# A change to a kernel

A Trainium2 kernel in raw Bass. Each change is traced through the code before it is run; then its result is given, and at the end why.

## The inputs

From the reference program:

~~~python
kernel_name = 'mk_decoder_postln_d1_seqx_r8_5c6ec9'
~~~

The reference program's inputs, by name, type and shape:

~~~text
x: float32 [16, 64, 256]
ctx_1024: float32 [16, 64, 128]
L0_attn_Wq: float32 [256, 256]
L0_attn_Wk: float32 [256, 256]
L0_attn_Wv: float32 [256, 256]
L0_attn_Wo: float32 [256, 256]
L0_attn_Wbeta: float32 [256, 16]
L0_attn_ln_w: float32 [16, 16]
L0_attn_ln_b: float32 [16, 16]
L0_attn_Wg1: float32 [256, 16]
L0_attn_Wg2: float32 [16, 256]
L0_attn_norm_w: float32 [256]
L0_xattn_Wq: float32 [256, 2048]
L0_xattn_Wk: float32 [128, 2048]
L0_xattn_Wv: float32 [128, 2048]
L0_xattn_Wo: float32 [2048, 256]
L0_xattn_gq: float32 [128]
L0_xattn_gk: float32 [128]
L0_ffn_w_gate_up: float32 [1408, 256]
L0_ffn_w_down: float32 [256, 704]
~~~

## The kernel

This version passes the check below. Parts that the changes do not touch are left out, as marked.

~~~python
from contextlib import ExitStack
import concourse.bass as bass
from concourse import mybir
F32 = mybir.dt.float32
BF16 = mybir.dt.bfloat16
ALU = mybir.AluOpType
ACT = mybir.ActivationFunctionType
AX = mybir.AxisListType
P = 128
B, T, D = 16, 64, 256
H, DH, C = 16, 16, 16
NCH = T // C
KT = D // P
XH, XD, CD = 16, 128, 128
FF = 704
NT = B * T // P
CW = KT * B * C
G = KT * B
NW1 = 2 * FF // P
NK2 = (FF + P - 1) // P
FFL = FF - (NK2 - 1) * P
FP = FF // 2
ROUND = 12582912.0
TTT_EPS, RMS_EPS, LN_EPS, Q_EPS = 1e-6, 1e-5, 1e-5, 1e-8
# ... lines 25 to 33 stand in the diff
    with stack:
        slab_words = 53200
        stack.enter_context(nc.sbuf_tensor("slab", [P, slab_words], F32))
        base = nc.sbuf_base - slab_words * 4
        cursor = [0]
        at_of = {}
        def place(name, words, dtype=F32, parts=P, over=None):
            n = words if dtype == F32 else words * 2
            if over:
                at_of[name] = at_of[over]
                return nc.alloc_sbuf_tensor_at(name, [parts, n], dtype, offset=base + at_of[over] * 4)
            at_of[name] = cursor[0]
            t = nc.alloc_sbuf_tensor_at(name, [parts, n], dtype, offset=base + cursor[0] * 4)
            cursor[0] += (words + 7) // 8 * 8
            assert cursor[0] <= slab_words, (name, cursor[0])
            return t
# ... lines 50 to 54 left out
        eps_t = place("eps_t", 8)
# ... lines 56 to 69 left out
        cursor[0] = kt_at
# ... lines 71 to 76 left out
        cursor[0] = kt_at + 6 * XH * P
# ... lines 78 to 80 left out
        cursor[0] = after_kt - BANK
        krow0 = place("krow0", BANK)
        assert cursor[0] == after_kt
        ak = place("ak", G * (C + 32), over="ctx2")
        ttt_at = cursor[0]
        kq = place("kq", NCH * G * 2 * C)
        xn = place("xn", NT * D, over="kq")
        xwk = place("xwk", XH * XD)
        ctxt = place("ctxt", B * T)
# ... lines 90 to 97 stand in the diff
        negeta = place("negeta", NCH * G)
        wR, bR, w2R = (place(n, KT * 32) for n in ("wR", "bR", "w2R"))
        nwc = place("nwc", KT * 32)
        chain_at = cursor[0]
        kR = place("kR", NCH * CW)
# ... lines 103 to 114 left out
        cursor[0] = chain_at
        khR, sq, gwx, xh = (place(n, w) for n, w in (("khR", CW), ("sq", CW), ("gwx", 2 * CW), ("xh", CW)))
        gw, gx = gwx[:, 0:CW], gwx[:, CW:2 * CW]
        dd = place("dd", CW, over="khR")
        uR = place("uR", CW, over="sq")
        us_ = place("us_", CW, over="gwx")
        ub = place("ub", 2 * CW)
        st = place("st", 2 * CW)
        sup = place("sup", CW)
        m12 = place("m12", 2 * G)
        m1, m2 = m12[:, 0:G], m12[:, G:2 * G]
        vs, sdc, rs, rn = (place(n, G) for n in ("vs", "sdc", "rs", "rn"))
        qhR, osq, oR = (place(n, CW) for n in ("qhR", "osq", "oR"))
        ovs, osd, ors = (place(n, G) for n in ("ovs", "osd", "ors"))
        cursor[0] = max(cursor[0], prelim_end)
        kb = place("kb", 2 * CW)
        wsc = place("wsc", 16)
        winv = place("winv", 16)
        ksq = place("ksq", 2 * BANK)
        cursor[0] = at_of["wR"]
# ... lines 135 to 141 stand in the diff
                     ("sx", 8 * 3), ("sh", 16), ("qf", D), ("yd", D), ("x3", 2 * D)):
            late[n] = place(n, w)
        xq = place("xq", D // 2, BF16)
# ... lines 145 to 148 left out
        cursor[0] = at_of["kq"] + NT * D
        x1t = place("x1t", 2 * KT * P)
        qtok = place("qtok", 2 * BANK)
# ... lines 152 to 165 stand in the diff
        kroot = nc.dram_tensor("kroot", [2, B // 2, XH, T], F32).ap()
        kscale = nc.dram_tensor("kscale", [B, XH * T], F32).ap()
        sems = {}
        def sem(name):
            if name not in sems:
                sems[name] = stack.enter_context(nc.semaphore(name))
            return sems[name]
        def groups(ap, w):
            return ap.rearrange("p (g w) -> p g w", w=w)
        def spread(ap, n, w):
            return ap.rearrange("p (g o) -> p g o", o=1).broadcast_to([P, n, w])
        def per_feature(ap):
# ... lines 178 to 183 stand in the diff
        jobs = []
        def job(kind, *key, by):
            jobs.append((kind, key, by))
# ... lines 187 to 192 left out
        for half in range(2):
            job("beta", half, by="act")
        for hh in range(KT):
# ... lines 196 to 226 left out
        def turn_emptied(kind, i, n=0):
            at = turn_of[(kind, i, n)]
# ... lines 229 to 241 left out
        def _(sp):
            def load(dst, src, name):
                sp.dma_start(dst, src).then_inc(sem("ld_" + name), 16)
            def load_x():
                flat = x.rearrange("b t d -> (b t) d")
                for half in range(2):
                    load(xn[:, half * 4 * D:(half + 1) * 4 * D].rearrange("p (i d) -> p i d", d=D),
                         flat[half * 512:(half + 1) * 512, :].rearrange("(i p) d -> p i d", p=P), "x")
# ... lines 250 to 253 left out
            for t, v in ((wR, ln_w.rearrange("h e -> (h e)")), (bR, ln_b.rearrange("h e -> (h e)"))):
                for j in range(4):
                    src = v.rearrange("(o a j w) -> o j a w", o=1, j=4, w=32)[:, j]
# ... lines 257 to 268 left out
            def roots_to_rows(half):
                sp.wait_ge(sem("k_rooted"), half + 1)
                krow = (krow0, krow1)[half]
                for odd in range(2):
                    at = 64 * half + 32 * odd
                    sp.dma_start(kroot[half].rearrange("b (r o) t -> o r b t", o=2)[odd],
                                 krow[at:at + XH // 2, :].rearrange("p (b t) -> p b t", t=T)).then_inc(sem("k_rows_out"), 16)
                sp.wait_ge(sem("k_rows_out"), 32 * (half + 1))
                sp.dma_start(kinv[:, half * T:(half + 1) * T], kroot[half].rearrange("b h t -> (b h) t")).then_inc(sem("k_roots_in"), 16)
            def scales_out(half):
                sp.wait_ge(sem("k_inverted"), half + 1)
                sp.dma_start(kscale[half * B // 2:(half + 1) * B // 2, :].rearrange("b (h t) -> (b h) t", t=T),
                             kinv[:, half * T:(half + 1) * T]).then_inc(sem("k_scales_out"), 16)
            def scale_rows(i):
                sp.wait_ge(sem("k_scales_out"), 16 * (i // 4 + 1))
                if i >= 2:
                    sp.wait_ge(sem("s_read"), i - 1)
# ... lines 286 to 301 stand in the diff
            for i in range(NT + 3):
                if i >= 3:
                    t = i - 3
                    sp.wait_ge(sem("x3_ready"), t + 1)
                    sp.dma_start(o[t * P:(t + 1) * P, :], x3[:, (t % 2) * D:(t % 2 + 1) * D]).then_inc(sem("stored%d" % (t % 2)), 16)
                if i + 2 < NT:
                    scale_rows(i + 2)
            sp.wait_ge(sem("stored0"), 16 * (NT // 2))
            sp.wait_ge(sem("stored1"), 16 * (NT // 2))
        @block.tensor
        def _(pe):
            mm = nc.tensor.matmul
# ... lines 314 to 320 left out
            def done(ins):
# ... lines 322 to 356 left out
            pe.wait_ge(sem("ld_ctx"), 32)
# ... lines 358 to 377 left out
            for n in range(4):
                k, part = n // 2, n % 2
# ... lines 380 to 408 left out
            def key_sum(n):
# ... lines 410 to 412 left out
                at = 31 - h // 2
                mm(bank(5)[rows, :], onehot[:, at:at + 32], ksq[:, (n % 2) * BANK:(n % 2 + 1) * BANK],
                   start=h < 2, stop=h >= XH - 2).then_inc(sem("k_summed"), 1)
            def key_unit(n):
                if n == 0:
                    pe.wait_ge(sem("ld_xwk"), 16)
                if n < NKU:
                    half, h = n // XH, n % XH
                    if n >= 2:
                        pe.wait_ge(sem("key_emptied"), n - 1)
                    mm(bank(6 + n % 2), xwk[:, h * XD:(h + 1) * XD], ctxt[:, half * BANK:(half + 1) * BANK], start=True, stop=True)\
                        .then_inc(sem("key_done"), 1)
                if n >= 2 and n % 2 == 0:
                    key_sum(n - 2)
                    key_sum(n - 1)
            def tiles(h):
# ... lines 429 to 443 stand in the diff
                for g, j, part in tiles(h):
                    col = (c * G + g) * 2 * C
                    last = mm(ps[part, g * GW:g * GW + 2 * C], st[part, g * 32:(g + 1) * 32],
                              kq[part, col:col + 2 * C], start=g % (BANK // GW) == 0, stop=False, skip_group_check=True)
                last.then_inc(sem("kh_done"), 1)
# ... lines 449 to 455 stand in the diff
                              ak[part, g * (C + 32):g * (C + 32) + w],
# ... lines 457 to 479 stand in the diff
                    wait(turn_emptied(*turns[at - 2][:3]))
                return 6 + at % 2
            def turn_done(ins):
                ins.then_inc(sem("turn_done"), 1)
            def q_quarter(i, qn):
# ... lines 485 to 497 stand in the diff
                if n >= 2:
                    pe.wait_ge(sem("tp_evac"), n - 1)
# ... lines 500 to 506 left out
            def p_transpose(i):
                pe.wait_ge(sem("p_ready"), i + 1)
                for n in range(2):
                    bk = open_tp("pt", i, n)
                    for t in range(4):
                        col = (i % 2) * XH * T + (n * 4 + t) * P
                        last = nc.tensor.transpose(bank(bk, P, t * P), pr[:, col:col + P], ident[:, :])
                    last.then_inc(sem("tp_done"), 1)
            def scores(i):
                pe.wait_ge(sem("tp_evac"), tp_of[("qt", i, 3)] + 1)
                if i >= 1:
                    pe.wait_ge(sem("s_read"), i)
                for h in range(XH):
                    for b2 in range(2):
                        last = mm(ps[b2 * T:(b2 + 1) * T, 4 * BANK + h * T:4 * BANK + (h + 1) * T],
                                  qt[:, h * P + b2 * T:h * P + (b2 + 1) * T],
                                  kt[:, (i * XH + h) * P + b2 * T:(i * XH + h) * P + (b2 + 1) * T], start=True, stop=True)
                last.then_inc(sem("sc_done"), 1)
            def context_sum(i, n):
# ... lines 526 to 531 stand in the diff
                turn_done(mm(bank(bk), ctx2[rows, b * CD:(b + 1) * CD],
                             pt[rows, :].rearrange("p (h q) -> p h q", q=P)[:, :, b2 * T:(b2 + 1) * T], start=True, stop=True))
# ... lines 534 to 549 left out
            def gate_up(i, pieces):
                pe.wait_ge(sem("tp_evac"), tp_of[("xqt", i, 0)] + 1)
                for n in pieces:
                    bk = open_turn("gu", i, n)
                    col = (n % 2) * FF + (n // 2) * FP
# ... lines 555 to 558 left out
            def h_transpose(i):
                pe.wait_ge(sem("hq_ready"), i + 1)
# ... lines 561 to 584 left out
                last.then_inc(sem("tp_done"), 1)
            pe.wait_ge(sem("o_feat"), NCH)
# ... lines 587 to 593 stand in the diff
                if last3:
                    ffn_down(i - 3)
# ... lines 596 to 635 left out
        def _(act):
            A = nc.scalar.activation
# ... lines 638 to 661 left out
            A(sd[:, :], ss[:, :], ACT.Sqrt, bias=eps_t[:, 0:1], scale=1.0).then_inc(sem("k_root"), 1)
# ... lines 663 to 665 left out
            for half in range(2):
                bk = job_at("beta", half)
                A(bgt[:, half * BANK:(half + 1) * BANK], bank(bk), ACT.Copy).then_inc(sem("bg_copied"), 1)
# ... lines 669 to 682 left out
            for n in range(3):
                bk = job_at("s1", n)
                w = min(BANK, NW1 * P - n * BANK)
                emptied(A(s1[:, n * BANK:n * BANK + w], bank(bk, w), ACT.Copy))
            for n in range(4):
                bk = job_at("w1t", n)
                k, part = n // 2, n % 2
                lo, hi = (0, 6) if part == 0 else (6, NW1)
# ... lines 691 to 697 stand in the diff
                      ACT.Copy, scale=mask_of(h)).then_inc(sem("kb_ready"), 1)
            act.wait_ge(sem("masks"), 2)
            act.wait_ge(sem("k_feat"), 1)
            k_blocks(0)
# ... lines 702 to 714 left out
            for k in range(KT):
                A(wo[:, k * D:(k + 1) * D], wo[:, k * D:(k + 1) * D], ACT.Copy, scale=nwc[:, k:k + 1]).then_inc(sem("wo_scaled"), 1)
            A(gks[:, 1:2], gks[:, 0:1], ACT.Copy, scale=gqs[:, 0:1]).then_inc(sem("gains"), 1)
            act.wait_ge(sem("gains"), 1)
            act.wait_ge(sem("consts"), 2)
            def key_roots(half):
                act.wait_ge(sem("k_summed"), (half + 1) * XH)
# ... lines 722 to 724 left out
            def key_unit(n):
                if n < NKU:
                    half, h = n // XH, n % XH
                    act.wait_ge(sem("key_done"), n + 1)
                    if n >= 2:
                        act.wait_ge(sem("k_summed"), n - 1)
                    A(ksq[:, (n % 2) * BANK:(n % 2 + 1) * BANK], bank(6 + n % 2), ACT.Square).then_inc(sem("k_squared"), 1)
                    if n == XH + 12:
                        act.wait_ge(sem("k_rows_out"), 32)
                    o = kt[:, :].rearrange("p (i h t) -> p h i t", h=XH, t=P)[:, h, half * 4:half * 4 + 4]
# ... lines 735 to 760 stand in the diff
                return 6 + at % 2
            def freed(ins):
                ins.then_inc(sem("turn_act"), 1)
            def q_quarter(i, qn):
                n = 4 * i + qn
# ... lines 766 to 768 left out
                if n >= 2:
                    j, m = (i, qn - 2) if qn >= 2 else (i - 1, qn + 2)
                    act.wait_ge(sem("tp_done"), tp_of[("qt", j, m)] + 1)
# ... lines 772 to 776 left out
                A(qtok[:, (n % 2) * BANK:(n % 2 + 1) * BANK], bank(n % 2), ACT.Copy).then_inc(sem("q_evac"), 1)
            def tp_out(kind, i, n=0):
                at = tp_of[(kind, i, n)]
                src = bank(2 + at % 2)
                act.wait_ge(sem("tp_done"), at + 1)
# ... lines 782 to 798 left out
            def context_out(i, n):
                b2, odd = n // 2, n % 2
# ... lines 801 to 849 left out
        def _(dve):
            V = nc.vector
            steps = [0]
            def step(ins):
                steps[0] += 1
                ins.then_inc(sem("dve_step"), 1)
                dve.wait_ge(sem("dve_step"), steps[0])
# ... lines 857 to 863 left out
            def weights_scale(name):
                src, n, w, q, at = ffn_weights[name]
# ... lines 866 to 869 left out
            def weights_rounded(name):
                src, n, w, q, at = ffn_weights[name]
# ... lines 872 to 898 left out
            V.tensor_reduce(ss[:, :], groups(tmp1[:, :], DH), AX.X, ALU.add).then_inc(sem("k_sumsq"), 1)
# ... lines 900 to 912 left out
            V.transpose(sgR[:, 0:B * T], tmp1[:, 0:B * T]).then_inc(sem("tmp_free"), 1)
# ... lines 914 to 918 left out
            V.tensor_tensor(pR[:, :], kR[:, :], pR[:, :], ALU.subtract).then_inc(sem("kv_rows"), 1)
            weights_scale("w2")
            dve.wait_ge(sem("prep_act"), emptied_by(index_of[("q", (1, 1))])[1])
            V.transpose(qbR[:, :], kq_g[:, 1]).then_inc(sem("q_rows"), 1)
            dve.wait_ge(sem("prep_act"), emptied_by(index_of[("gate", (1, 1))])[1])
            V.transpose(sgR[:, :], tmp1[:, :]).then_inc(sem("g_rows"), 1)
            weights_rounded("w2")
            ak_g = groups(ak[:, :], C + 32)
            def kb_rows(c):
                dve.wait_ge(sem("kb_ready"), 2 * (c + 1))
                if c == 0:
                    dve.wait_ge(sem("job_done"), index_of[("ctxt", (1,))] + 1)
                if c >= 1:
# ... lines 932 to 985 stand in the diff
                dve.wait_ge(sem("mg_done"), 2 * c + h + 1)
                V.transpose(half_of(qhR, h, C), half_bank(h, C, 2 * C)).then_inc(sem("qh_read"), 1)
                if c < NCH - 1:
                    own = slice(h * CW, (h + 1) * CW)
                    dve.wait_ge(sem("qh_read"), 2 * c + h + 1)
                    if c == 0:
                        V.transpose(groups(st[:, own], 32), half_bank(h, 2 * C, GW)).then_inc(sem("s_ready"), 1)
                    else:
# ... lines 994 to 1013 stand in the diff
                ins = V.transpose(o, oR[:, :])
                ins.then_inc(sem("o_feat"), 1)
            def key_scales(half):
# ... lines 1017 to 1049 stand in the diff
            def turn(kind, i, n=0):
                at = turn_of[(kind, i, n)]
                dve.wait_ge(sem("turn_done"), at + 1)
                return 6 + at % 2
# ... lines 1054 to 1064 left out
            def quantise(dst, src, scale_to):
                step(V.tensor_reduce(am[:, 0:1], src, AX.X, ALU.max, apply_absolute_value=True))
                step(V.tensor_scalar(scale_to, am[:, 0:1], 1.0 / 127.0, Q_EPS, ALU.mult, ALU.max))
                step(V.reciprocal(inv[:, 0:1], scale_to))
                step(V.tensor_scalar(dst[0], src, inv[:, 0:1], ROUND, ALU.mult, ALU.add))
                return V.tensor_scalar(dst[1], dst[0], ROUND, None, ALU.subtract)
            def sh_of(t):
                return sh[:, 8 * (t % 2):8 * (t % 2) + 1]
            def x3_out(t):
                step(V.scalar_tensor_tensor(out=rr[:, :], in0=yd[:, :], scalar=sh_of(t), in1=x2[:, (t % 3) * D:(t % 3 + 1) * D],
                                            op0=ALU.mult, op1=ALU.add))
                norm_stats(rr[:, :])
                if t >= 2:
                    dve.wait_ge(sem("stored%d" % (t % 2)), 16 * (t // 2))
                norm_apply(x3[:, (t % 2) * D:(t % 2 + 1) * D], rr[:, :]).then_inc(sem("x3_ready"), 1)
                dve.wait_ge(sem("x3_ready"), t + 1)
            dve.wait_ge(sem("ld_x"), 64)
            for i, cur, prev, last2, last3, nxt, nxt2 in pipeline():
                if last3:
                    bk = turn("down", i - 3)
                    freed(V.tensor_tensor(yd[:, :], bank(bk, D), s2[:, :], ALU.mult), "down", i - 3)
                    if i != NT + 1:
                        x3_out(i - 3)
                if nxt2:
                    bk = turn("wo", i + 2)
                    freed(V.tensor_tensor(rr[:, :], bank(bk, D), xn[:, (i + 2) * D:(i + 3) * D], ALU.add), "wo", i + 2)
                    norm_stats(rr[:, :])
                if last2:
                    t = i - 2
                    sc = sx[:, 8 * (t % 3):8 * (t % 3) + 1]
                    for n in range(2):
                        bk = turn("gu", t, 2 * n)
                        V.tensor_tensor(gs[:, n * FP:(n + 1) * FP], bank(bk, FP), s1[:, n * FP:(n + 1) * FP], ALU.mult).then_inc(sem("turn_dve"), 1)
                        bk = turn("gu", t, 2 * n + 1)
                        V.tensor_tensor(us[:, n * FP:(n + 1) * FP], bank(bk, FP), s1[:, FF + n * FP:FF + (n + 1) * FP], ALU.mult).then_inc(sem("turn_dve"), 1)
# ... lines 1100 to 1106 stand in the diff
                if cur:
                    z = pr[:, (i % 2) * XH * T:(i % 2 + 1) * XH * T]
                    s = ps[:, 4 * BANK:6 * BANK]
# ... lines 1110 to 1115 left out
                    step(V.tensor_reduce(mx[:, :], groups(z, T), AX.X, ALU.max))
                    V.tensor_tensor(groups(z, T), groups(z, T), spread(mx[:, :], XH, T), ALU.subtract).then_inc(sem("s_shifted"), 1)
                    if i == 0:
                        dve.wait_ge(sem("s_shifted"), 1)
# ... lines 1120 to 1126 stand in the diff
                    dve.wait_ge(sem("e_ready"), i + 1)
                    step(V.tensor_reduce(sm[:, :], groups(z, T), AX.X, ALU.add))
                    V.reciprocal(rsm[:, :], sm[:, :]).then_inc(sem("rsm_ready"), 1)
                    if i == 0:
                        dve.wait_ge(sem("rsm_ready"), 1)
                        V.tensor_tensor(groups(z, T), groups(z, T), spread(rsm[:, :], XH, T), ALU.mult).then_inc(sem("p_ready"), 1)
                if prev:
# ... lines 1134 to 1141 left out
                    quantise((qf[:, :], xq[:, :]), xo, sx[:, 8 * (t % 3):8 * (t % 3) + 1]).then_inc(sem("xq_ready"), 1)
        @block.gpsimd
        def _(pool):
            GP = nc.gpsimd
            steps = [0]
            def step(ins):
                steps[0] += 1
                ins.then_inc(sem("pool_step"), 1)
                pool.wait_ge(sem("pool_step"), steps[0])
            GP.memset(wg2[:, :], 0.0).then_inc(sem("wg2_zero"), 1)
# ... lines 1152 to 1172 left out
            GP.memset(onehot[:, 31:32], 1.0).then_inc(sem("mask_parts"), 1)
# ... lines 1174 to 1182 left out
            def p_rows(c):
                own = slice(c * CW, (c + 1) * CW)
                step(GP.tensor_tensor(chunk4(pR[:, own]), chunk4(pR[:, own]), per_feature(bR[:, :]), ALU.add))
                GP.tensor_tensor(chunk4(pR[:, own]), chunk4(pR[:, own]), per_feature(wR[:, :]), ALU.mult).then_inc(sem("p_rows"), 1)
# ... lines 1187 to 1196 left out
            for c in range(NCH):
                own = slice(c * CW, (c + 1) * CW)
                GP.tensor_tensor(chunk4(qbR[:, own]), chunk4(qbR[:, own]), per_feature(bR[:, :]), ALU.add).then_inc(sem("q_bias"), 1)
# ... lines 1200 to 1220 stand in the diff
                pool.wait_ge(sem("var_ready"), norms[0])
                step(GP.tensor_scalar(rstd[:, 1:2], mv[:, 1:2], LN_EPS, None, ALU.add))
                GP.tensor_tensor(rstd[:, 0:1], rstd[:, 1:2], mhalf[:, 0:1], ALU.pow).then_inc(sem("rstd_ready"), 1)
            pool.wait_ge(sem("o_feat"), NCH)
            for i, cur, prev, last2, last3, nxt, nxt2 in pipeline():
                if last3:
                    inverse_root()
                if cur:
# ... lines 1229 to 1231 left out
                    GP.tensor_tensor(rq[:, :], rq[:, :], mhalf[:, :], ALU.pow).then_inc(sem("rq_ready"), 1)
                if nxt2:
                    inverse_root()
                if cur and i > 0:
                    pool.wait_ge(sem("rq_ready"), i + 1)
                    pool.wait_ge(sem("s_shifted"), i + 1)
                    GP.tensor_tensor(groups(z, T), groups(z, T), spread(rq[:, :], XH, T), ALU.mult).then_inc(sem("z_ready"), 1)
                    pool.wait_ge(sem("rsm_ready"), i + 1)
                    GP.tensor_tensor(groups(z, T), groups(z, T), spread(rsm[:, :], XH, T), ALU.mult).then_inc(sem("p_ready"), 1)
# ... lines 1241 to 1246 left out
def kernel(**inputs):
# ... lines 1248 to 1253 left out
    for name in _INS:
        a = _np.ascontiguousarray(inputs[name])
        arrays[f"in_{name}_dram"] = a
        args.append(nc.dram_tensor(f"in_{name}_dram", a.shape, _mybir.dt.from_np(a.dtype), kind="ExternalInput").ap())
    for i, (shape, dtype) in enumerate(_OUTS):
        dt = _mybir.dt.from_np(_np.dtype(dtype))
        args.append(nc.dram_tensor(f"out_{i}_dram", shape, dt, kind="ExternalOutput").ap())
# ... lines 1261 to 1264 left out
~~~

## The check

Each version is built for the chip and then run in the instruction-level simulator with its race detector on. The run must end, and the outputs must be finite and agree with the reference within bounds. A version can fail by a data race, a semaphore race, a deadlock, NaN or inf, wrong values, a read of memory that it has not written, or a refusal by the build. The simulator fills memory that was never written with NaN and refuses most reads of bytes that still belong to an earlier tile.

## Change 1, to the kernel above

~~~diff
--- before.py
+++ after.py
@@ -25,9 +25,7 @@
 BANK = 512
 GW = 2 * C + 32
 NKU = 2 * XH
-KEY_UNITS = [range(0, 9), range(9, 17), range(17, 25), range(25, NKU + 1)]
-FIRST_UNITS = [3, 2, 2, 2]
-EARLY_UNITS = [7, 7, 7, 8]
+KEY_PLACES = [(2, 1, 2, 2, 1), (1, 2, 1, 1, 2, 1), (1, 2, 1, 1, 2, 1), (1, 2, 3, 2)]
 def decoder_block(nc, x, ctx_in, Wq, Wk, Wv, Wo, Wbeta, ln_w, ln_b, Wg1, Wg2, norm_w,
                   XWq, XWk, XWv, XWo, gq, gk, w1_in, w2_in, out):
     stack = ExitStack()
@@ -90,8 +88,6 @@
         krow1 = place("krow1", BANK, over="ctxt")
         pR = place("pR", NCH * CW)
         onehot = place("onehot", 64)
-        after_hq = at_of["kq"] + NT * D + 2 * KT * P + 3 * BANK + XH * P + 4 * FF + FF // 2
-        cursor[0] = max(cursor[0], (after_hq + 7) // 8 * 8)
         kinv = place("kinv", P)
         qbR = place("qbR", NCH * CW)
         sgR = place("sgR", NCH * CW)
@@ -135,7 +131,8 @@
         rr = place("rr", D)
         assert cursor[0] <= chain_at
         cursor[0] = chain_at
-        xwq = place("xwq", KT * XH * XD)
+        qt = place("qt", XH * P)
+        pr = place("pr", 2 * XH * T)
         assert cursor[0] <= at_of["sup"]
         late = {}
         for n, w in (("pt", XH * T), ("x2", 3 * D), ("st6", 8), ("mv", 8), ("rstd", 8), ("am", 8), ("inv", 8),
@@ -152,14 +149,20 @@
         qjunk = place("qjunk", BANK)
         assert cursor[0] <= at_of["xwk"]
         cxp = place("cxp", XH * P)
-        gs, sg, us, hh_ = (place(n, FF) for n in ("gs", "sg", "us", "hh"))
+        gs = place("gs", FF)
+        assert cursor[0] <= at_of["pR"]
+        xwq = []
+        for n, at in enumerate((at_of["pR"], at_of["qbR"], at_of["sgR"], at_of["pR"] + KT * BANK)):
+            cursor[0] = at
+            xwq.append(place("xwq%d" % n, KT * BANK))
+        cursor[0] = at_of["qbR"] + KT * BANK
+        us = place("us", FF)
+        assert cursor[0] <= at_of["sgR"]
+        cursor[0] = at_of["sgR"] + KT * BANK
+        sg = place("sg", FF)
         hq = place("hq", FF // 2, BF16)
-        assert cursor[0] <= at_of["qbR"]
-        cursor[0] = at_of["qbR"]
-        qt = place("qt", XH * P)
-        pr = place("pr", 2 * XH * T)
         qraw_ss, rq, mx, sm, rsm = (place(n, XH) for n in ("qss", "rq", "mx", "sm", "rsm"))
-        assert cursor[0] <= chain_at
+        assert cursor[0] <= at_of["wR"]
         ps = stack.enter_context(nc.psum_tensor("ps", [P, 8 * BANK], F32))
         def bank(n, w=BANK, at=0):
             return ps[:, n * BANK + at:n * BANK + at + w]
@@ -178,6 +181,8 @@
             return ap.rearrange("p (a o w) -> p a o w", o=1, w=32).broadcast_to([P, KT, B // 2, 32])
         def chunk4(ap):
             return ap.rearrange("p (a b w) -> p a b w", a=KT, w=32)
+        def half_feature(ap, h):
+            return ap[:, h * 32:(h + 1) * 32].rearrange("p (o w) -> p o w", o=1).broadcast_to([P, B // 2, 32])
         def mask_of(h):
             return mask_h[:, h * C:h * C + 1]
         kq_g = kq[:, :].rearrange("p (g t s) -> p t g s", t=2, s=C)
@@ -286,16 +291,24 @@
                 for b2 in range(2):
                     sp.dma_start(rkb[b2 * T:(b2 + 1) * T, (i % 2) * XH * T:(i % 2 + 1) * XH * T],
                                  kscale[2 * i + b2:2 * i + b2 + 1, :].broadcast_to([T, XH * T])).then_inc(sem("ld_rkb%d" % (i % 2)), 16)
+            def load_xwq(qn):
+                load(xwq[qn][:, :].rearrange("p (k n) -> p k n", k=KT),
+                     XWq[:, qn * BANK:(qn + 1) * BANK].rearrange("(k p) n -> p k n", p=P), "xwq%d" % qn)
             roots_to_rows(0)
+            sp.wait_ge(sem("mg_done"), 2 * 2)
+            load_xwq(0)
+            load_x()
             scales_out(0)
+            sp.wait_ge(sem("og_ready"), 2)
+            load_xwq(1)
+            load_xwq(2)
             roots_to_rows(1)
             sp.wait_ge(sem("mg_done"), 2 * NCH)
-            load(xwq[:, :].rearrange("p (k n) -> p k n", k=KT), XWq.rearrange("(k p) n -> p k n", p=P), "xwq")
-            load_x()
+            load_xwq(3)
+            sp.wait_ge(sem("k_summed"), NKU)
+            scale_rows(0)
             for half in range(2):
                 load(ctx2[half * T:(half + 1) * T, :].rearrange("p (b c) -> p b c", c=CD), ctx_in.rearrange("b s c -> s b c"), "ctx")
-            sp.wait_ge(sem("k_summed"), NKU)
-            scale_rows(0)
             scale_rows(1)
             scales_out(1)
             o = out.rearrange("b t d -> (b t) d")
@@ -429,15 +442,15 @@
                 for g in range(h * B, (h + 1) * B):
                     for j in range(4):
                         yield g, j, slice(32 * j, 32 * j + 32)
-            def scores_ttt(c):
-                pe.wait_ge(sem("kb_ready"), 2 * (c + 1))
-                if c >= 1:
-                    pe.wait_ge(sem("at_ready"), c)
-                for h in range(KT):
-                    for g, j, part in tiles(h):
-                        col = ((c * G + g) * 2 + 1) * C
-                        last = mm(ps[part, 4 * BANK + g * C:4 * BANK + (g + 1) * C], kb[part, g * 32:(g + 1) * 32],
-                                  kq[part, col:col + C], start=True, stop=True)
+            def scores_ttt(c, h):
+                if h == 0:
+                    pe.wait_ge(sem("kb_ready"), 2 * (c + 1))
+                    if c >= 1:
+                        pe.wait_ge(sem("at_ready"), c)
+                for g, j, part in tiles(h):
+                    col = ((c * G + g) * 2 + 1) * C
+                    last = mm(ps[part, 4 * BANK + g * C:4 * BANK + (g + 1) * C], kb[part, g * 32:(g + 1) * 32],
+                              kq[part, col:col + C], start=True, stop=True)
                 last.then_inc(sem("a_done"), 1)
             def state_products(c, h):
                 pe.wait_ge(sem("s_ready"), 2 * (c - 1) + h + 1)
@@ -449,7 +462,7 @@
             def own_terms(c, h):
                 pe.wait_ge(sem("at_ready"), c + 1)
                 pe.wait_ge(sem("kbr_ready"), c + 1)
-                pe.wait_ge(sem("ub_ready"), 4 * (c + 1))
+                pe.wait_ge(sem("ub_ready"), 4 * (2 * c + h + 1))
                 w = C + 32 if c < NCH - 1 else C
                 for g, j, part in tiles(h):
                     last = mm(ps[part, g * GW + C:g * GW + C + w], ub[part, g * 32:(g + 1) * 32],
@@ -457,23 +470,32 @@
                               start=c == 0 and g % (BANK // GW) == 0, stop=True, skip_group_check=True)
                 last.then_inc(sem("mg_done"), 1)
             wait(emptied_by(max(n for n in range(len(jobs)) if n % 8 == 4)))
-            scores_ttt(0)
+            scores_ttt(0, 0)
+            scores_ttt(0, 1)
             for by in ("act", "dve"):
                 pe.wait_ge(sem("prep_" + by), sum(1 for j in jobs if j[2] == by))
+            units = iter(range(NKU + 1))
+            def keys(n):
+                for _ in range(n):
+                    key_unit(next(units))
             for c in range(NCH):
-                for n in KEY_UNITS[c][:FIRST_UNITS[c]]:
-                    key_unit(n)
+                places = iter(KEY_PLACES[c])
+                if c >= 1:
+                    state_products(c, 0)
+                    keys(next(places))
+                    state_products(c, 1)
+                keys(next(places))
                 if c < NCH - 1:
-                    scores_ttt(c + 1)
-                for n in KEY_UNITS[c][FIRST_UNITS[c]:EARLY_UNITS[c]]:
-                    key_unit(n)
+                    scores_ttt(c + 1, 0)
+                    keys(next(places))
+                    scores_ttt(c + 1, 1)
+                keys(next(places))
                 own_terms(c, 0)
+                keys(next(places))
                 own_terms(c, 1)
-                for n in KEY_UNITS[c][EARLY_UNITS[c]:]:
-                    key_unit(n)
-                if c < NCH - 1:
-                    state_products(c + 1, 0)
-                    state_products(c + 1, 1)
+                for n in places:
+                    keys(n)
+            key_unit(next(units))
             def open_turn(kind, i, n=0):
                 at = turn_of[(kind, i, n)]
                 if at >= 2:
@@ -485,13 +507,13 @@
                 n = 4 * i + qn
                 if qn == 0:
                     pe.wait_ge(sem("tp_evac"), tp_of[("x1t", i, 0)] + 1)
-                if n == 0:
-                    pe.wait_ge(sem("ld_xwq"), 16)
+                if i == 0:
+                    pe.wait_ge(sem("ld_xwq%d" % qn), 16)
                 if n >= 2:
                     pe.wait_ge(sem("q_evac"), n - 1)
                 for k in range(KT):
                     last = mm(bank(n % 2), x1t[:, (i % 2) * D + k * P:(i % 2) * D + (k + 1) * P],
-                              xwq[:, k * XH * XD + qn * BANK:k * XH * XD + (qn + 1) * BANK], start=k == 0, stop=k == KT - 1)
+                              xwq[qn][:, k * BANK:(k + 1) * BANK], start=k == 0, stop=k == KT - 1)
                 last.then_inc(sem("q_done"), 1)
             def open_tp(*key):
                 n = tp_of[key]
@@ -526,6 +548,8 @@
                 b2, odd = n // 2, n % 2
                 if n == 0:
                     pe.wait_ge(sem("tp_evac"), tp_of[("pt", i, 1)] + 1)
+                    if i == 0:
+                        pe.wait_ge(sem("ld_ctx"), 64)
                 bk = open_turn("cp", i, n)
                 rows = slice(odd * T, odd * T + T)
                 b = 2 * i + b2
@@ -587,7 +611,6 @@
             pe.wait_ge(sem("wo_scaled"), KT)
             pe.wait_ge(sem("key_emptied"), NKU)
             pe.wait_ge(sem("k_rooted"), 2)
-            pe.wait_ge(sem("ld_ctx"), 64)
             for i, cur, prev, last2, last3, nxt, nxt2 in pipeline():
                 if cur:
                     q_quarter(i, 0)
@@ -691,7 +714,7 @@
                 emptied(A(w1t[:, (k * NW1 + lo) * P:(k * NW1 + hi) * P], bank(bk).bitcast(BF16)[:, 0:(hi - lo) * P], ACT.Copy))
             def k_blocks(c):
                 if c >= 1:
-                    act.wait_ge(sem("a_done"), c)
+                    act.wait_ge(sem("a_done"), 2 * c)
                     act.wait_ge(sem("kbr_ready"), c)
                 for h in range(2):
                     A(kb[:, :].rearrange("p (g h s) -> p h g s", h=2, s=C)[:, h], kq_g[:, 0, c * G:(c + 1) * G],
@@ -735,26 +758,48 @@
                     A(o, bank(6 + n % 2).rearrange("p (i t) -> p i t", t=P), ACT.Copy, scale=gks[:, 1:2]).then_inc(sem("key_emptied"), 1)
                 if n >= XH and n % XH == 0:
                     key_roots(n // XH - 1)
-            def root_of(vs, out, ready, n, done):
+            def root_of(src, dst, ready, n, done):
                 act.wait_ge(sem(ready), n)
-                A(out[:, :], vs[:, :], ACT.Sqrt, bias=eps_t[:, 0:1], scale=1.0 / DH).then_inc(sem(done), 1)
+                A(dst, src, ACT.Sqrt, bias=eps_t[:, 0:1], scale=1.0 / DH).then_inc(sem(done), 1)
+            def state_root(c, h):
+                own = slice(h * B, (h + 1) * B)
+                root_of(vs[:, own], sdc[:, own], "vs_ready", 2 * (c - 1) + h + 1, "sd_ready")
+            def output_square(c):
+                act.wait_ge(sem("qh_read"), 2 * c + 2)
+                A(osq[:, :], qhR[:, :], ACT.Square).then_inc(sem("o_squared"), 1)
+            def gated_square(c):
+                act.wait_ge(sem("og_ready"), c + 1)
+                A(osq[:, :], oR[:, :], ACT.Square).then_inc(sem("o_squared"), 1)
+            def output_root(n):
+                root_of(ovs[:, :], osd[:, :], "ovs_ready", n, "osd_ready")
+            units = iter(range(NKU + 1))
+            def keys(n):
+                for _ in range(n):
+                    key_unit(next(units))
             for c in range(NCH):
-                units = KEY_UNITS[c]
+                places = KEY_PLACES[c]
+                if c == 0:
+                    k_blocks(1)
+                    for n in places:
+                        keys(n)
+                    continue
+                output_square(c - 1)
+                keys(places[0])
+                state_root(c, 0)
                 if c < NCH - 1:
                     k_blocks(c + 1)
-                key_unit(units[0])
-                if c > 0:
-                    root_of(vs, sdc, "vs_ready", c, "sd_ready")
-                for n in units[1:EARLY_UNITS[c]]:
-                    key_unit(n)
-                if c > 0:
-                    root_of(ovs, osd, "ovs_ready", 2 * c, "osd_ready")
-                for n in units[EARLY_UNITS[c]:]:
-                    key_unit(n)
-                if c < NCH - 1:
-                    root_of(ovs, osd, "ovs_ready", 2 * c + 1, "osd_ready")
-            root_of(ovs, osd, "ovs_ready", 2 * NCH - 1, "osd_ready")
-            root_of(ovs, osd, "ovs_ready", 2 * NCH, "osd_ready")
+                keys(places[1])
+                output_root(2 * c - 1)
+                state_root(c, 1)
+                for n in places[2:-2]:
+                    keys(n)
+                gated_square(c - 1)
+                keys(places[-2])
+                output_root(2 * c)
+                keys(places[-1])
+            key_unit(next(units))
+            output_root(2 * NCH - 1)
+            output_root(2 * NCH)
             def turn(kind, i, n=0):
                 at = turn_of[(kind, i, n)]
                 act.wait_ge(sem("turn_done"), at + 1)
@@ -932,54 +977,61 @@
                     dve.wait_ge(sem("mg_done"), 2 * c)
                 V.transpose(ak_g[:, :, C:C + 32], groups(kb[:, :], 32)).then_inc(sem("kbr_ready"), 1)
             def a_masked(c):
-                dve.wait_ge(sem("a_done"), c + 1)
+                dve.wait_ge(sem("a_done"), 2 * (c + 1))
                 m = tri[:, :].rearrange("p (o s) -> p o s", o=1).broadcast_to([P, G, C])
                 V.tensor_tensor(ak_g[:, :, 0:C], groups(bank(4), C), m, ALU.mult).then_inc(sem("at_ready"), 1)
             def half_bank(h, lo, hi):
                 return ps[:, h * B * GW:(h + 1) * B * GW].rearrange("p (g w) -> p g w", w=GW)[:, :, lo:hi]
             def half_of(t, h, w):
                 return groups(t[:, h * B * w:(h + 1) * B * w], w)
-            def chain(c):
-                own = slice(c * CW, (c + 1) * CW)
-                ne = negeta[:, c * G:(c + 1) * G]
+            def half(t, h, w=CW // 2):
+                return t[:, h * w:(h + 1) * w]
+            def state_read(c, h):
+                dve.wait_ge(sem("kh_done"), 2 * (c - 1) + h + 1)
+                step(V.transpose(half_of(khR, h, C), half_bank(h, 0, C)))
+                step(V.tensor_tensor(half(sq, h), half(khR, h), half(khR, h), ALU.mult))
+                V.tensor_reduce(half(vs, h, B), groups(half(sq, h), DH), AX.X, ALU.add).then_inc(sem("vs_ready"), 1)
+            def chain(c, h):
+                at = c * CW + h * CW // 2
+                p = pR[:, at:at + CW // 2]
+                ne = negeta[:, c * G + h * B:c * G + (h + 1) * B]
+                gwx_h = half(gwx, h, CW)
+                gw, gx = gwx_h[:, 0:CW // 2], gwx_h[:, CW // 2:CW]
+                m12_h = half(m12, h, G)
+                m1, m2 = m12_h[:, 0:B], m12_h[:, B:G]
+                x, d, u, usw, r, n = half(xh, h), half(dd, h), half(uR, h), half(us_, h), half(rs, h, B), half(rn, h, B)
                 if c == 0:
                     dve.wait_ge(sem("kv_rows"), 1)
                     dve.wait_ge(sem("p_rows"), 1)
-                    step(V.tensor_reduce(m1, groups(pR[:, own], DH), AX.X, ALU.add))
-                    step(V.tensor_scalar(rn[:, :], ne, TTT_EPS ** -0.5, None, ALU.mult))
-                    step(V.scalar_tensor_tensor(out=groups(dd[:, :], DH), in0=spread(m1, G, DH), scalar=-1.0 / DH,
-                                                in1=groups(pR[:, own], DH), op0=ALU.mult, op1=ALU.add))
-                    step(V.tensor_tensor(groups(uR[:, :], DH), groups(dd[:, :], DH), spread(rn[:, :], G, DH), ALU.mult))
+                    step(V.tensor_reduce(m1, groups(p, DH), AX.X, ALU.add))
+                    step(V.tensor_scalar(n, ne, TTT_EPS ** -0.5, None, ALU.mult))
+                    step(V.scalar_tensor_tensor(out=groups(d, DH), in0=spread(m1, B, DH), scalar=-1.0 / DH,
+                                                in1=groups(p, DH), op0=ALU.mult, op1=ALU.add))
                 else:
-                    for h in range(KT):
-                        dve.wait_ge(sem("kh_done"), 2 * (c - 1) + h + 1)
-                        step(V.transpose(half_of(khR, h, C), half_bank(h, 0, C)))
-                    step(V.tensor_tensor(sq[:, :], khR[:, :], khR[:, :], ALU.mult))
-                    V.tensor_reduce(vs[:, :], groups(sq[:, :], DH), AX.X, ALU.add).then_inc(sem("vs_ready"), 1)
-                    dve.wait_ge(sem("sd_ready"), c)
-                    step(V.reciprocal(rs[:, :], sdc[:, :]))
-                    step(V.tensor_tensor(groups(xh[:, :], DH), groups(khR[:, :], DH), spread(rs[:, :], G, DH), ALU.mult))
-                    step(V.tensor_tensor(chunk4(gw), chunk4(xh[:, :]), per_feature(w2R[:, :]), ALU.mult))
+                    dve.wait_ge(sem("sd_ready"), 2 * (c - 1) + h + 1)
+                    step(V.reciprocal(r, half(sdc, h, B)))
+                    step(V.tensor_tensor(groups(x, DH), groups(half(khR, h), DH), spread(r, B, DH), ALU.mult))
+                    step(V.tensor_tensor(groups(gw, 32), groups(x, 32), half_feature(w2R, h), ALU.mult))
                     dve.wait_ge(sem("p_rows"), c + 1)
-                    step(V.tensor_tensor(gw, gw, pR[:, own], ALU.add))
-                    step(V.tensor_tensor(gx, gw, xh[:, :], ALU.mult))
-                    V.tensor_tensor(rn[:, :], rs[:, :], ne, ALU.mult)
-                    step(V.tensor_reduce(m12[:, :], groups(gwx[:, :], DH), AX.X, ALU.add))
-                    step(V.scalar_tensor_tensor(out=groups(dd[:, :], DH), in0=spread(m1, G, DH), scalar=-1.0 / DH,
+                    step(V.tensor_tensor(gw, gw, p, ALU.add))
+                    step(V.tensor_tensor(gx, gw, x, ALU.mult))
+                    V.tensor_tensor(n, r, ne, ALU.mult)
+                    step(V.tensor_reduce(m12_h, groups(gwx_h, DH), AX.X, ALU.add))
+                    step(V.scalar_tensor_tensor(out=groups(d, DH), in0=spread(m1, B, DH), scalar=-1.0 / DH,
                                                 in1=groups(gw, DH), op0=ALU.mult, op1=ALU.add))
-                    step(V.tensor_tensor(groups(gx, DH), groups(xh[:, :], DH), spread(m2, G, DH), ALU.mult))
-                    step(V.scalar_tensor_tensor(out=dd[:, :], in0=gx, scalar=-1.0 / DH, in1=dd[:, :], op0=ALU.mult, op1=ALU.add))
-                    step(V.tensor_tensor(groups(uR[:, :], DH), groups(dd[:, :], DH), spread(rn[:, :], G, DH), ALU.mult))
-                V.stream_shuffle(us_[:, :], uR[:, :], [(n + C) % 32 for n in range(32)]).then_inc(sem("u_swapped"), 1)
+                    step(V.tensor_tensor(groups(gx, DH), groups(x, DH), spread(m2, B, DH), ALU.mult))
+                    step(V.scalar_tensor_tensor(out=d, in0=gx, scalar=-1.0 / DH, in1=d, op0=ALU.mult, op1=ALU.add))
+                step(V.tensor_tensor(groups(u, DH), groups(d, DH), spread(n, B, DH), ALU.mult))
+                V.stream_shuffle(usw, u, [(n + C) % 32 for n in range(32)]).then_inc(sem("u_swapped"), 1)
                 if c >= 1:
-                    dve.wait_ge(sem("mg_done"), 2 * c)
-                def ub_part(h, odd):
-                    o = ub[:, :].rearrange("p (m o h e) -> p o h m e", o=2, h=2, e=DH)[:, odd, h]
-                    src = (uR if h == odd else us_)[:, :].rearrange("p (m h e) -> p h m e", h=2, e=DH)[:, h]
-                    V.tensor_scalar(o, src, mask_of(h), None, ALU.mult).then_inc(sem("ub_ready"), 1)
+                    dve.wait_ge(sem("mg_done"), 2 * (c - 1) + h + 1)
+                def ub_part(m, odd):
+                    o = half(ub, h, CW).rearrange("p (m o h e) -> p o h m e", o=2, h=2, e=DH)[:, odd, m]
+                    src = (u if m == odd else usw).rearrange("p (m h e) -> p h m e", h=2, e=DH)[:, m]
+                    V.tensor_scalar(o, src, mask_of(m), None, ALU.mult).then_inc(sem("ub_ready"), 1)
                 ub_part(0, 0)
                 ub_part(1, 1)
-                dve.wait_ge(sem("u_swapped"), c + 1)
+                dve.wait_ge(sem("u_swapped"), 2 * c + h + 1)
                 ub_part(0, 1)
                 ub_part(1, 0)
             def after_own_terms(c, h):
@@ -994,20 +1046,15 @@
                         step(V.transpose(groups(sup[:, :], 32), half_bank(h, 2 * C, GW)))
                         V.tensor_tensor(st[:, own], st[:, own], sup[:, :], ALU.add).then_inc(sem("s_ready"), 1)
                         dve.wait_ge(sem("s_ready"), 2 * c + h + 1)
+            def output_sums(n):
+                dve.wait_ge(sem("o_squared"), n)
+                V.tensor_reduce(ovs[:, :], groups(osq[:, :], DH), AX.X, ALU.add).then_inc(sem("ovs_ready"), 1)
+            def output_inverse(n):
+                dve.wait_ge(sem("osd_ready"), n)
+                V.reciprocal(ors[:, :], osd[:, :]).then_inc(sem("ors_ready"), 1)
             def mean_square(x):
                 step(V.tensor_tensor(osq[:, :], x, x, ALU.mult))
                 V.tensor_reduce(ovs[:, :], groups(osq[:, :], DH), AX.X, ALU.add).then_inc(sem("ovs_ready"), 1)
-            def out_a(c):
-                dve.wait_ge(sem("qh_read"), 2 * c + 2)
-                mean_square(qhR[:, :])
-            def out_a2(c):
-                dve.wait_ge(sem("osd_ready"), 2 * c + 1)
-                V.reciprocal(ors[:, :], osd[:, :]).then_inc(sem("ors_ready"), 1)
-            def out_b(c):
-                dve.wait_ge(sem("og_ready"), c + 1)
-                mean_square(oR[:, :])
-                dve.wait_ge(sem("osd_ready"), 2 * c + 2)
-                V.reciprocal(ors[:, :], osd[:, :]).then_inc(sem("ors_ready"), 1)
             def out_c(c):
                 dve.wait_ge(sem("og_final"), c + 1)
                 o = ogt[:, :].rearrange("p (a b c s) -> p c a b s", a=KT, b=B, c=NCH)[:, c]
@@ -1017,33 +1064,40 @@
                 dve.wait_ge(sem("k_roots_in"), 16 * (half + 1))
                 own = slice(half * T, (half + 1) * T)
                 V.reciprocal(kinv[:, own], kinv[:, own]).then_inc(sem("k_inverted"), 1)
-            kb_rows(0)
-            a_masked(0)
             for c in range(NCH):
-                chain(c)
                 if c >= 1:
-                    out_b(c - 1)
+                    state_read(c, 0)
+                kb_rows(c)
+                a_masked(c)
+                if c >= 2:
+                    out_c(c - 2)
+                chain(c, 0)
+                if c >= 1:
+                    state_read(c, 1)
+                    output_sums(2 * c - 1)
+                    output_inverse(2 * c - 1)
+                chain(c, 1)
+                if c >= 1:
+                    dve.wait_ge(sem("qh_used"), c)
+                if c >= 2:
+                    key_scales(c - 2)
                 after_own_terms(c, 0)
-                if 1 <= c < NCH - 1:
-                    out_c(c - 1)
+                if c >= 1:
+                    output_sums(2 * c)
                 after_own_terms(c, 1)
-                if c < NCH - 1:
-                    kb_rows(c + 1)
-                    a_masked(c + 1)
-                if c >= NCH - 2:
-                    key_scales(c - (NCH - 2))
-                out_a(c)
-                if c == NCH - 1:
-                    out_c(c - 1)
-                out_a2(c)
-            own = slice((NCH - 1) * CW, NCH * CW)
-            dve.wait_ge(sem("q_bias"), NCH)
+                if c >= 1:
+                    output_inverse(2 * c)
+            dve.wait_ge(sem("qh_read"), 2 * NCH)
+            mean_square(qhR[:, :])
+            out_c(NCH - 2)
+            output_inverse(2 * NCH - 1)
+            dve.wait_ge(sem("out_terms"), 2)
             dve.wait_ge(sem("ors_ready"), 2 * NCH - 1)
             step(V.tensor_tensor(groups(oR[:, :], DH), groups(qhR[:, :], DH), spread(ors[:, :], G, DH), ALU.mult))
-            step(V.tensor_tensor(chunk4(oR[:, :]), chunk4(oR[:, :]), per_feature(wR[:, :]), ALU.mult))
-            step(V.tensor_tensor(oR[:, :], oR[:, :], qbR[:, own], ALU.add))
-            V.tensor_tensor(oR[:, :], oR[:, :], sgR[:, own], ALU.mult).then_inc(sem("og_ready"), 1)
-            out_b(NCH - 1)
+            step(V.tensor_tensor(oR[:, :], oR[:, :], sgR[:, (NCH - 1) * CW:NCH * CW], ALU.mult))
+            step(V.tensor_tensor(oR[:, :], oR[:, :], qbR[:, (NCH - 1) * CW:NCH * CW], ALU.add))
+            mean_square(oR[:, :])
+            output_inverse(2 * NCH)
             dve.wait_ge(sem("ors_ready"), 2 * NCH)
             V.tensor_tensor(groups(oR[:, :], DH), groups(oR[:, :], DH), spread(ors[:, :], G, DH), ALU.mult).then_inc(sem("og_final"), 1)
             out_c(NCH - 1)
@@ -1100,7 +1154,7 @@
                 if last2:
                     dve.wait_ge(*turn_emptied("gu", t, 3))
                     dve.wait_ge(sem("sg_ready"), 2 * t + 2)
-                    step(V.scalar_tensor_tensor(out=hh_[:, :], in0=us[:, :], scalar=sc, in1=sg[:, :], op0=ALU.mult, op1=ALU.mult))
+                    step(V.scalar_tensor_tensor(out=us[:, :], in0=us[:, :], scalar=sc, in1=sg[:, :], op0=ALU.mult, op1=ALU.mult))
                 if nxt2:
                     norm_apply(xn[:, (i + 2) * D:(i + 3) * D], rr[:, :]).then_inc(sem("x1_ready"), 1)
                     dve.wait_ge(sem("x1_ready"), i + 3)
@@ -1120,7 +1174,7 @@
                         dve.wait_ge(sem("rq_ready"), 1)
                         V.tensor_tensor(groups(z, T), groups(z, T), spread(rq[:, :], XH, T), ALU.mult).then_inc(sem("z_ready"), 1)
                 if last2:
-                    quantise((gs[:, :], hq[:, :]), hh_[:, :], sh_of(i - 2)).then_inc(sem("hq_ready"), 1)
+                    quantise((gs[:, :], hq[:, :]), us[:, :], sh_of(i - 2)).then_inc(sem("hq_ready"), 1)
                     if i == NT + 1:
                         x3_out(i - 3)
                 if cur:
@@ -1200,21 +1254,25 @@
             def out_gated(c):
                 own = slice(c * CW, (c + 1) * CW)
                 pool.wait_ge(sem("ors_ready"), 2 * c + 1)
-                if c == 0:
-                    pool.wait_ge(sem("q_bias"), NCH)
-                    pool.wait_ge(sem("g_rows"), 1)
-                step(GP.tensor_tensor(groups(oR[:, :], DH), groups(qhR[:, :], DH), spread(ors[:, :], G, DH), ALU.mult))
+                if c >= 1:
+                    pool.wait_ge(sem("o_feat"), c)
+                GP.tensor_tensor(groups(oR[:, :], DH), groups(qhR[:, :], DH), spread(ors[:, :], G, DH), ALU.mult).then_inc(sem("qh_used"), 1)
+                pool.wait_ge(sem("qh_used"), c + 1)
                 step(GP.tensor_tensor(chunk4(oR[:, :]), chunk4(oR[:, :]), per_feature(wR[:, :]), ALU.mult))
                 step(GP.tensor_tensor(oR[:, :], oR[:, :], qbR[:, own], ALU.add))
                 GP.tensor_tensor(oR[:, :], oR[:, :], sgR[:, own], ALU.mult).then_inc(sem("og_ready"), 1)
             def out_scaled(c):
                 pool.wait_ge(sem("ors_ready"), 2 * c + 2)
                 GP.tensor_tensor(groups(oR[:, :], DH), groups(oR[:, :], DH), spread(ors[:, :], G, DH), ALU.mult).then_inc(sem("og_final"), 1)
-            for c in range(NCH):
-                if c >= 1:
-                    out_gated(c - 1)
-                if c >= 1:
-                    out_scaled(c - 1)
+            pool.wait_ge(sem("q_bias"), NCH)
+            pool.wait_ge(sem("g_rows"), 1)
+            own = slice((NCH - 1) * CW, NCH * CW)
+            GP.tensor_tensor(qbR[:, own], qbR[:, own], sgR[:, own], ALU.mult).then_inc(sem("out_terms"), 1)
+            pool.wait_ge(sem("out_terms"), 1)
+            GP.tensor_tensor(chunk4(sgR[:, own]), chunk4(sgR[:, own]), per_feature(wR[:, :]), ALU.mult).then_inc(sem("out_terms"), 1)
+            for c in range(NCH - 1):
+                out_gated(c)
+                out_scaled(c)
             norms = [0]
             def inverse_root():
                 norms[0] += 1
~~~

### Trace

1. The diff, hunk by hunk.
 - `KEY_UNITS` becomes `KEY_PLACES`.
 - The `after_hq` cursor floor goes.
 - `qt`, `pr` move to `chain_at`; `xwq` becomes four pieces over `pR`, `qbR`, `sgR`; `us`, `sg`, `hq` move.
 - `half_feature` is added.
 - SP loads XWq in four parts, `load_x` moves earlier, `scale_rows(0)` moves.
 - PE: `scores_ttt(c, h)`, two `a_done` per chunk, `ub_ready` 4 per half, a new interleave of key units.
 - PE: `ld_xwq%d` waits, and `ld_ctx` 64 moved into `context_sum`.
 - ACT: `a_done` 2c, roots per half, squares on ACT (`o_squared`), a new loop.
 - DVE: chain per half, `state_read`, `output_sums`, `output_inverse`, a new loop, a new last chunk; `hh_` becomes `us`.
 - Pool: `qh_used`, `out_terms`, changed waits in `out_gated`.

2. Is the space sound? CW = 512, G = 32. From `chain_at`: khR 512, sq 512, gwx 1024, xh 512, ub 1024, st 1024, so `sup` lies at 4608, and qt 2048 + pr 2048 = 4096 fits. From `kq`: 2048 + 512 + 1024 + 512 = 4096, equal to the start of `xwk`; cxp and gs bring it to 6848, under `pR` at 7168. In `qbR`, 1024 + 704 = 1728 of 2048. From `sgR`, 1024 + 704 + 352 + 80 = 2160 against 2048 + 128 (negeta) = 2176 up to `wR`. All asserts hold, and the slab does not grow.

3. Do the key places cover the units? The rows sum to 8, 8, 8, 8. PE takes five places at c = 0 (2 | scores | 1 | scores | 2 | own | 2 | own | 1), six at c = 1 and 2, four at c = 3 (1, 2, 3, 2). One more `key_unit(next(units))` follows the loop on both PE and ACT. Units: c = 0 has 0..7, c = 1 has 8..15, c = 2 has 16..23, c = 3 has 24..31, and unit 32 comes after the loop. The iterator holds 33, so it is used up exactly.

4. PE banks. A half has 16 groups of 64 words, two banks. `own_terms(c, 0)` waits `ub_ready` 4(2c+1), which DVE reaches only after `state_read(c, 0)` emptied banks 0 and 1; half 1 waits 4(2c+2), after `state_read(c, 1)`. Could the start flag of `state_products(c, 0)` clear sums still in use? It waits `s_ready` 2(c-1)+1, given after the `qh_read` transpose and the read into `sup` (at c = 1 straight into `st`). The Trainium skill's PSUM page says a first matmul clears bits of its own bank only, so half 1 is untouched. This closes.

5. Bank 4: `scores_ttt(c+1, 0)` waits `at_ready` c+1, given by `a_masked(c)`, which waits `a_done` 2(c+1), both halves. `k_blocks(c)` waits `a_done` 2c and `kbr_ready` c. At c = 1 that is 2 and 1, met by scores(0) and `kb_rows(0)`. It closes.

6. Square and root counts. ACT at c = 1 gives `o_squared` 1 (`output_square(0)`) and 2 (`gated_square(0)`); DVE waits 1 and 2. At c = 3 they are 5 and 6. `ors` is overwritten by `output_inverse(2c-1)` only after `out_c(c-2)` waited `og_final` c-1, so Pool's earlier read is done. `qhR` is overwritten after the `qh_used` c wait and after `osq` was summed. No race appears here.

7. Does the engine order close for c = 1? PE: state(1,0), unit 8, state(1,1), units 9 and 10, scores(2,0), unit 11, scores(2,1), unit 12, own 0, units 13 and 14, own 1, unit 15. ACT: square(0), unit 8, state_root(1,0), k_blocks(2), units 9 and 10, output_root(1), state_root(1,1), units 11 and 12, gated_square(0), units 13 and 14, output_root(2), unit 15. output_root(2) needs `ovs_ready` 2, from `output_sums(2)` after `after_own_terms(1, 0)`, which needs `mg_done` 3; PE issues it after unit 12. Each wait points backwards, so c = 1 runs.

8. c = 2 adds `key_scales(0)` on DVE: `dve.wait_ge(sem("k_roots_in"), 16 * (half + 1))`, value 16. SP's `roots_to_rows(0)` supplies it after `k_rooted` 1. ACT calls key_roots by `if n >= XH and n % XH == 0: key_roots(n // XH - 1)`; with XH = 16, unit 16 calls key_roots(0). Unit 16 is the first place of c = 2, before `state_root(2, 0)`. PE's unit 16 also makes key sums 14 and 15, so `k_summed` 16 is reached. It closes.

9. c = 3 adds `key_scales(1)`, needing `k_roots_in` 32. SP's `roots_to_rows(1)` has `sp.wait_ge(sem("k_rooted"), half + 1)`, value 2. key_roots(1) is called at n = 32 alone, and by step 3 unit 32 lies after the ACT loop. What stands before it on ACT? The c = 3 iteration: square(2), unit 24, state_root(3,0), units 25 and 26, output_root(5), state_root(3,1), no middle places, gated_square(2), units 27 to 29, `output_root(2 * c)` = output_root(6), units 30 and 31, then unit 32.

10. output_root(6) waits `ovs_ready` 6. DVE's increments: output_sums 1 and 2 at c = 1, 3 and 4 at c = 2, 5 and 6 at c = 3; `mean_square` adds more only after the loop. DVE's c = 3 order: chain(3,0), state_read(3,1), output_sums(5), output_inverse(5), chain(3,1), wait `qh_used` 3, `key_scales(1)`, after_own_terms(3,0), `output_sums(6)`. So the sixth increment stands behind `key_scales(1)`.

11. Can another source break the ring? The body of `key_roots` is partly left out, but its first line waits `k_summed` 32, and key sums 30 and 31 come with PE's unit 32, after own_terms(3,1). PE's unit 32 further needs `key_emptied` and `k_squared` of units 30 and 31, which ACT has queued behind output_root(6). So `k_summed` stops at 30 at most, and even an unseen `k_rooted` increment inside key_roots could not run. The ring: DVE waits `k_roots_in` 32, SP waits `k_rooted` 2, ACT waits `ovs_ready` 6, DVE.

12. Remaining places. SP's `mg_done` 4 precedes loads into kq chunks 0 and 1 and `pR` chunks 0 and 1, whose readers have finished by then; `og_ready` 2 covers `qbR` and `sgR` chunks 0 and 1. `gwx` and `us_` overlap across halves only on DVE, in queue order with the steps waited. Nothing earlier fails.

13. Weighing: the ring of step 11 depends on no timing, since every engine's order is fixed, and it is met in the last chunk's chain before any output is stored. No race, build fault or value fault was found ahead of it. The forecast is a deadlock in chunk 3 at `key_scales(1)`.

Verdict before the run: it deadlocks (chance of passing: 2 in 100).

### Result

The version deadlocked.

~~~text
DeadlockException: Deadlock detected!
simulate(): machine quiescent with 24 timeline(s) still parked — deadlock:
  core 0 I-2038: parked on SemWait { wait: SyncWait { sync_type: semaphore, id: 149, ant_name: Some("k_squared"), wait_mode: sem_ge_imm, wait_value: Some(31), wait_reg: None }, receive_overhead_ns: 29 }
  core 0 I-211: parked on SemWait { wait: SyncWait { sync_type: semaphore, id: 116, ant_name: Some("k_rooted"), wait_mode: sem_ge_imm, wait_value: Some(2), wait_reg: None }, receive_overhead_ns: 0 }
  core 0 I-3520: parked on SemWait { wait: SyncWait { sync_type: semaphore, id: 179, ant_name: Some("ovs_ready"), wait_mode: sem_ge_imm, wait_value: Some(6), wait_reg: None }, receive_overhead_ns: 8 }
  core 0 I-4484: parked on SemWait { wait: SyncWait { sync_type: semaphore, id: 118, ant_name: Some("k_roots_in"), wait_mode: sem_ge_imm, wait_value: Some(32), wait_reg: None }, receive_overhead_ns: 7 }
[cut]
~~~

## Trying a fix

Steps 9 to 11 found it: `k_roots_in` 32 is DVE in `key_scales(1)`, `k_rooted` 2 is SP, `ovs_ready` 6 is ACT, and `k_squared` 31 is PE's trailing unit 32. The repair must let DVE publish sums 6 and 7 first, so only `key_scales(1)` moves behind the loop.

~~~diff
--- before.py
+++ after.py
@@ -1080,6 +1080,6 @@
                 if c >= 1:
                     dve.wait_ge(sem("qh_used"), c)
-                if c >= 2:
-                    key_scales(c - 2)
+                if c == NCH - 2:
+                    key_scales(0)
                 after_own_terms(c, 0)
                 if c >= 1:
@@ -1092,4 +1092,5 @@
             out_c(NCH - 2)
             output_inverse(2 * NCH - 1)
+            key_scales(1)
             dve.wait_ge(sem("out_terms"), 2)
             dve.wait_ge(sem("ors_ready"), 2 * NCH - 1)
~~~

ACT can pass `output_root(6)`, run units 30 to 32 and `key_roots(1)`, then `output_root(7)`, whose sum DVE has already issued. `key_scales(1)` then waits only on SP, whose earlier `og_ready` 2 is met. It still precedes the `gs` writes over `krow1`, and SP needs `k_inverted` 2 only for `scales_out(1)`. No space or count changes. The remaining risk is a race in the moved loads or in the last chunk, hidden by the deadlock. Chance of passing: 80 in 100.

The patched version passed the check.

The pass confirms that the cycle is gone and that neither the moved loads nor the last chunk hid a failure; it was not run on a chip. The patch cures the fault and keeps the change, except that `key_scales(1)` now stands behind the chunk loop. "must let DVE publish sums 6 and 7 first" is false for 7: `key_roots(1)` stands ahead of `output_root(7)` on ACT, so sum 6 suffices.

## Why change 1 failed

The deciding orders are in the code, and an instruction stream does not pass its own unmet wait. The hang page of the Trainium skill lists unsatisfiable waits as a cause of hangs, so a chip would hang too. Before the change, ACT had units 25 to 32 ahead of the root that waits 6, and PE had them ahead of `own_terms(3, 0)`. On the DVE, `out_b(2)` and `after_own_terms(3, 1)` came before `key_scales(1)`.

The trace in hindsight. The forecast was right, and steps 9 to 11 decided it. Step 11 is false in one clause: "PE's unit 32 further needs `key_emptied`". That wait stands under `if n < NKU:`, and 32 is not below 32, so unit 32 waits only in its two key sums. The count "`k_summed` stops at 30" recounts correctly, since unit 30 issues sums 28 and 29. The increment of `k_rooted` lies in left-out lines, which step 11 allowed for; the parked wait at 2 settles that it did not come. The trace named no second fault, and the patched version showed none.

To carry over. When work shared by several engines is spread anew over a chunk loop, and its last unit moves past the loop's end, list every wait inside the loop that needs that unit's result, and follow each engine's order back from it.
